# A change to a kernel

A Trainium2 kernel in raw Bass. Each change is traced through the code before it is run; then its result is given, and at the end why.

## The inputs

The reference program's inputs, by name, type and shape:

~~~text
x: float32 [6250, 256]
src: int32 [206250]
dst: int32 [206250]
L0_gnn_Wq: float32 [256, 25]
L0_gnn_bq: float32 [25]
L0_gnn_Wk: float32 [256, 25]
L0_gnn_bk: float32 [25]
L0_mix_Wq: float32 [256, 256]
L0_mix_bq: float32 [256]
L0_mix_Wk: float32 [256, 256]
L0_mix_bk: float32 [256]
L0_mix_Wv: float32 [256, 256]
L0_mix_bv: float32 [256]
L0_mix_Wo: float32 [256, 256]
L0_mix_bo: float32 [256]
L0_mix_W1: float32 [256, 1024]
L0_mix_b1: float32 [1024]
L0_mix_W2: float32 [1024, 256]
L0_mix_b2: float32 [256]
L0_mix_ln1_g: float32 [256]
L0_mix_ln1_b: float32 [256]
L0_mix_ln2_g: float32 [256]
L0_mix_ln2_b: float32 [256]
L0_ffn_router_w: float32 [8, 256]
L0_ffn_w1: float32 [8, 256, 256]
L0_ffn_b1: float32 [8, 256]
L0_ffn_w2: float32 [8, 256, 256]
L0_ffn_b2: float32 [8, 256]
~~~

## The kernel

This version passes the check below. Parts that the changes do not touch are left out, as marked.

~~~python
from contextlib import ExitStack
import numpy as np
import concourse.bass as bass
from concourse import mybir
F32 = mybir.dt.float32
BF16 = mybir.dt.bfloat16
I32 = mybir.dt.int32
U32 = mybir.dt.uint32
ALU = mybir.AluOpType
ACT = mybir.ActivationFunctionType
AX = mybir.AxisListType
P = 128
NODES, D = 6250, 256
NB = (NODES + P - 1) // P
NPAD = NB * P
LAST = NODES - (NB - 1) * P
EDGES = 206250
TPP = 13
NT = TPP * P
CH = 36
GT = 6
NG = CH // GT
# ... lines 23 to 25 left out
SM = 25
ROW = 284
C1, CQ, CW = D, D + 1, D + 1 + SM
AGG = D + 1
HEADS, HD = 8, 32
FF = 1024
FC = FF // P
# ... lines 33 to 38 stand in the diff
R_END = 6 * D
R_BK, R_BV, R_BQK = 0, D, 2 * D
# ... lines 41 to 48 stand in the diff
def chain_of(eng, signal, step, fence=None):
    semaphore, per = signal
    count = [0]
    def tick(ins):
# ... lines 53 to 55 left out
    def wait(n=None):
        eng.wait_ge(semaphore, at(signal, step, count[0] if n is None else n))
    def link(ins, hold=False):
        tick(ins)
        wait()
        if hold:
            fence()
# ... lines 63 to 65 left out
def graph_block(nc, xpad, src_t, dst_t, dst_n, rowvec, firstvec, colvec, wqk, wq, wkv, wo, w1, w2, rw, ew1, ew2, eb2, out):
    ctx = ExitStack()
    with ctx:
        def sb(name, shape, dt=F32):
            return ctx.enter_context(nc.sbuf_tensor(name, shape, dt))
        def ps(name, shape, dt=F32):
            return ctx.enter_context(nc.psum_tensor(name, shape, dt))
        def sem(name):
            return ctx.enter_context(nc.semaphore(name))
        def sig(name, per=1):
            return sem(name), per
        table = nc.dram_tensor("node_table", (NPAD, ROW), F32).ap()
        knode = nc.dram_tensor("node_keys", (NPAD, 3 * SM), BF16).ap()
# ... lines 79 to 81 left out
        flat = rows[:, :, :, :].rearrange("p a b c -> p (a b c)")
        xall = flat[:, 0:NB * D].rearrange("p (b d) -> p b d", d=D)
        o = NB * D
        t_max, t_min, t_idx, t_tmp = [flat[:, o + i * NT:o + (i + 1) * NT] for i in range(4)]
# ... lines 86 to 88 left out
        mx = sb("max_partial", [P, GT, P])
# ... lines 90 to 97 left out
        kcur = sb("block_keys", [P, 2, 3 * SM], BF16)
        own = sb("own_rows", [P, 2, ROW])
# ... lines 100 to 103 left out
        identf = sb("ident_f", [P, P])
# ... lines 105 to 110 left out
        s_wqk = sb("w_graph_qk", [P, 2, 2 * SM])
        s_wq = sb("w_mix_q", [P, 2, D])
        s_wo = sb("w_mix_o", [P, 2, D])
        s_w1 = sb("w_ff1", [P, 2, FF])
        s_w2 = sb("w_ff2", [P, FC, D])
        s_rw = sb("w_router", [P, 2, EXP])
        s_e1 = sb("w_expert1", [P, EXP, 2, D])
        s_e2 = sb("w_expert2", [P, EXP, 2, D])
        s_eb2 = sb("b_expert2", [EXP, D])
        rv = sb("row_vectors", [P, R_END])
        cv = sb("col_vectors", [P, V_END])
        bq1 = sb("bq_plus_1", [P, 2])
# ... lines 123 to 130 stand in the diff
        dn = onehot[:, 0:2 * TPP, :].rearrange("p a b -> p (a b)").bitcast(I32).rearrange("p (a b) -> p a b", b=P)
        iota_i = farm[:, 0, 0:2 * TPP, :].rearrange("p a b -> p (a b)").bitcast(I32)
        pflat = prod[:, :, :].rearrange("p a b -> p (a b)")
        qkb = pflat[:, 0:4 * SM].rearrange("p (a b) -> p a b", a=2)
        kr = pflat[:, 4 * SM:6 * SM].rearrange("p (a b) -> p a b", a=2)
        kf, qkp = pflat[:, 6 * SM:7 * SM], pflat[:, 7 * SM:8 * SM]
        kvm = sb("kv_blocks", [P, 2, P + 4])
        xd = sb("block_x", [P, 2, 2, D])
        xt = sb("xn_t", [P, 2, P])
        qm = sb("q_min", [P, 2, P])
        den = sb("attn_den", [P, 2, HEADS])
        att = sb("attn", [P, D])
        rowsum = sb("block_rows", [P, 4, D])
        y1, x1, xr, xm = [rowsum[:, i, :] for i in range(4)]
        s_wkv = rowsum[:, :, :].rearrange("p (c a) d -> p c (a d)", c=2)
        fv = xd[:, :, :, :].rearrange("p a b d -> p (a b d)")[:, 0:F_END]
        hff = sb("h_ff", [P, FC, P])
        xt0 = hff[:, 0:4, :].rearrange("p a b -> p (a b)").rearrange("p (a b) -> p a b", a=2)
# ... lines 149 to 151 left out
        rt = sb("router", [P, 4, EXP])
        rts = sb("router_small", [P, 8])
        ridx = sb("router_idx", [P, 8], U32)
        ct = sb("combine_t", [EXP, P])
        iota8 = sb("iota8", [P, EXP])
        rl = sb("inv_sum", [P, 1])
        b_t = [ps(f"bank_t{i}", [P, GT, P], BF16) for i in range(2)]
        b_s = ps("bank_scores", [P, 512])
        b_m = ps("bank_max", [P, 512])
        b_a = ps("bank_agg", [P, 512])
        b_d = [ps(f"bank_d{i}", [P, 512]) for i in range(3)]
# ... lines 163 to 171 stand in the diff
        s_blk, s_blk_w, s_ctl = sem("block_range_ready"), sem("block_range_stored"), sem("control_loaded")
        s_set = sem("dve_setup_chain")
        s_kvz, s_kvm = sem("kv_zeroed"), sem("kv_blocks_ready")
# ... lines 175 to 188 stand in the diff
                "ke": sig(f"{tag}_keys_spread", NG),
                "ku": sig(f"{tag}_keys_used", NG),
                "mx": sig(f"{tag}_max_rows_ready"),
                "mt": sig(f"{tag}_max_transposed"),
                "sh": sig(f"{tag}_shift_ready"),
                "me": sig(f"{tag}_shift_spread"),
                "eb": sig(f"{tag}_exp_bias_ready"),
                "es": sig(f"{tag}_old_scale_ready"),
                "w": sig(f"{tag}_weights_ready", NP),
                "wu": sig(f"{tag}_weights_used", NP),
                "agg": sig(f"{tag}_aggregate_ready"),
# ... lines 200 to 207 stand in the diff
        d_out = sem("d_out_stored")
        (d_t1, d_xt, d_q, d_qm, d_qe, d_qphi, d_at, d_att, d_t2, d_attT, d_o, d_x1, d_t3, d_x1T) = [
            sig("d_" + n) for n in ("xn_transposed", "xn_t_ready", "q_ready", "qmin_ready", "qexp_ready", "qphi_ready",
# ... lines 211 to 218 left out
        d_eh, d_eg, d_ey, d_eu = [sig("d_" + n, EXP // 2) for n in ("expert_h_ready", "expert_gelu_ready",
                                                                   "expert_y_ready", "expert_y_used")]
        d_chain = sig("d_dve_chain", D_CHAIN)
        b_sig = sig("block_base_moved")
# ... lines 223 to 238 stand in the diff
            step(NB - 1, 0, (NB - 1) // 2, after=False, masks_ahead=False)
            last(NB - 1, 0, (NB - 1) // 2)
        def in_order(*parts):
            for stage in ORDER:
# ... lines 243 to 245 left out
        def further_chunks(eng, block, body, counter):
            more = eng.value_load(ctl[0:1, bass.ds(block + P, 1)], min_val=0, max_val=NT // CH)
            with eng.If(more > 0):
                with eng.Fori(0, more) as c:
                    k = eng.snap(counter, min_val=0, max_val=NB * NT // CH)
                    eng.drain().then_inc(v_meet, 1)
                    eng.wait_ge(v_meet, k * 10 + 5)
                    fence(eng)
                    body(k, c)
                    eng.drain().then_inc(v_meet, 1)
                    eng.wait_ge(v_meet, k * 10 + 10)
                    fence(eng)
                    eng.reg_add(counter, counter, 1)
        block = ctx.enter_context(nc.Block())
# ... lines 260 to 285 stand in the diff
            def load_edges(s, place, G, extra=0):
                lo = sp.value_load(ctl[0:1, bass.ds(s, 1)], min_val=0, max_val=EDGES // P)
                tile = nc.s_assert_within(lo + extra, 0, NT - CH, skip_runtime_bounds_check_because=(
                    "a chunk starts at one of its block's tiles, before the padding"))
                sp.dma_start(src_i[:, place, :], src_t[:, bass.ds(tile, CH)]).then_inc(G["idx"][place], 16)
                sp.dma_start(dst_i[:, place, :], dst_t[:, bass.ds(tile, CH)]).then_inc(G["idx"][place], 16)
            def load(s, par, first=False):
                if not first:
                    sp.wait_ge(M["eb"][0], at(M["eb"], s - 2))
                    fence(sp)
                load_edges(s, par, M)
            def load_keys(s, par):
                sp.dma_start(kcur[:, par, :], knode[bass.ds(s * P, P), :]).then_inc(M["key"][par], 16)
            def load_own(s, par, first=False):
                if not first:
                    sp.wait_ge(M["agg"][0], at(M["agg"], s - 2))
                    fence(sp)
                sp.dma_start(own[:, par, :], table[bass.ds(s * P, P), :]).then_inc(M["own"][par], 16)
            def load_x(b, par):
                sp.dma_start(xd[:, par, 0, :], xpad[bass.ds(b * P, P), :]).then_inc(d_x[par], 16)
                sp.dma_start(xd[:, par, 1, :], table[bass.ds(b * P, P), 0:D]).then_inc(d_x[par], 16)
            def more(s, par):
                def body(k, c):
                    load_edges(s, 2, V, (c + 1) * CH)
                further_chunks(sp, s, body, counter)
            def store(b):
                sp.wait_ge(d_eu[0], at(d_eu, b))
                fence(sp)
                sp.dma_start(out[bass.ds(b * P, P), :], res[:, :]).then_inc(d_out, 16)
            def step(s, par, ahead=True, nxt=True):
                if ahead:
                    load(s + 2, par)
                more(s, par)
                if ahead:
                    load_keys(s + 2, par)
                    load_own(s + 2, par)
                store(s - 1)
                if nxt:
                    load_x(s + 1, 1 - par)
# ... lines 325 to 333 left out
            with sp.Fori(0, (NB - 3) // 2) as i:
                step(i * 2 + 1, 1)
                step(i * 2 + 2, 0)
            step(NB - 2, 1, ahead=False)
            step(NB - 1, 0, ahead=False, nxt=False)
            store(NB - 1)
            sp.wait_ge(d_out, 16 * NB)
        @block.gpsimd
        def _(pool):
            nc.gpsimd.iota(iota_i[:, :], pattern=[[1, NT]], base=0, channel_multiplier=0).then_inc(s_pool, 1)
            nc.gpsimd.iota(coli[:, 0:1], pattern=[[0, 1]], base=0, channel_multiplier=P).then_inc(s_pool, 1)
            nc.gpsimd.memset(identf[:, :], 0.0).then_inc(s_pool, 1)
            pool.wait_ge(s_pool, 3)
            nc.gpsimd.affine_select(out=identf[:, :], in_=identf[:, :], compare_op=ALU.not_equal, fill=1.0, base=0,
                                    pattern=[[-1, P]], channel_multiplier=1).then_inc(s_pool, 1)
# ... lines 349 to 356 stand in the diff
                    if free is not None:
                        free((g * GT + GT + PT - 1) // PT)
                    for j in range(g * GT, (g + 1) * GT):
                        nc.gpsimd.indirect_dma_start(
                            out=rows[:, par, j, :], out_offset=None, in_=table,
                            in_offset=bass.IndirectOffsetOnAxis(ap=src_i[:, place, j:j + 1], axis=0),
                        ).then_inc(G["gat"][place][g], 16)
            def gather(s, par, h, first=False):
                pool.wait_ge(M["idx"][par], h * 32 + 32)
                fence(pool)
                def free(q):
                    pool.wait_ge(M["wu"][0], at(M["wu"], s - 2, q))
                    fence(pool)
                gather_chunk(par, par, M, None if first else free)
            def more(s, par):
                def body(k, c):
                    pool.wait_ge(V["idx"][2], k * 32 + 32)
                    fence(pool)
                    gather_chunk(par, 2, V)
# ... lines 376 to 378 left out
            with pool.Fori(0, (NB - 3) // 2) as i:
# ... lines 380 to 383 left out
            more(NB - 3, 0)
            gather(NB - 1, 0, (NB - 1) // 2)
            more(NB - 2, 1)
# ... lines 387 to 410 stand in the diff
            def onehots(s, G, g):
                act.wait_ge(G["tr"][0], at(G["tr"], s, g + 1))
                nc.scalar.activation(onehot[:, g * GT:(g + 1) * GT, :], b_t[g % 2][:, :, :], ACT.Identity,
                                     bias=1.0, scale=1.0 / BIG).then_inc(G["oh"][0], 1)
            def weights(s, par, G, q, first=False):
                if q == 0:
                    act.wait_ge(G["eb"][0], at(G["eb"], s))
                    nc.scalar.activation(sm[:, par, 5:6], sm[:, par, 4:5], ACT.Exp).then_inc(G["es"][0], 1)
                if q >= RING:
                    act.wait_ge(G["wu"][0], at(G["wu"], s, q - RING + 1))
                elif not first:
                    act.wait_ge(G["wu"][0], at(G["wu"], s - 1, NP - RING + q + 1))
                for j in range(q * PT, (q + 1) * PT):
                    ins = nc.scalar.activation(wgt[:, j % (RING * PT), :], farm[:, par, j, :], ACT.Exp,
                                               bias=ebias[:, par, j:j + 1])
                ins.then_inc(G["w"][0], 1)
            def front_parts(f):
                return {f"t{g}": (lambda g=g: onehots(f, M, g)) for g in range(NG)}
            def weight_parts(s, par, first):
                return {f"w{q}": (lambda q=q: weights(s, par, M, q, first)) for q in range(NP)}
            flat2 = lambda t: t[:, :, :].rearrange("p a b -> p (a b)")
            def dense_parts(b):
                def evac(dst, src, ready, done):
                    act.wait_ge(ready[0], at(ready, b))
                    nc.scalar.activation(dst, src, ACT.Copy).then_inc(done[0], 1)
                def phi():
                    act.wait_ge(d_qm[0], at(d_qm, b))
                    nc.scalar.activation(flat2(qm), flat2(qm), ACT.Exp).then_inc(d_qe[0], 1)
# ... lines 439 to 448 left out
                def gelu(p):
                    act.wait_ge(d_eh[0], at(d_eh, b, p + 1))
                    for e in range(2):
                        for m in range(2):
                            c = V_EB1 + (2 * p + e) * 2 + m
                            ins = nc.scalar.activation(hex_[:, p % 2, e, m, :],
                                                       b_d[1 + p % 2][:, (2 * e + m) * P:(2 * e + m + 1) * P],
                                                       ACT.Gelu, bias=cv[:, c:c + 1])
                    ins.then_inc(d_eg[0], 1)
                turned = lambda ready, done: (lambda: evac(flat2(xt), b_d[0][:, 0:D], ready, done))
                return {
                    "xt": turned(d_t1, d_xt), "q": phi, "attT": turned(d_t2, d_attT), "x1T": turned(d_t3, d_x1T),
                    "f1a": lambda: relu(0), "f1b": lambda: relu(1), "xmT": turned(d_t4, d_xmT), "lg": router,
                    "h0": lambda: gelu(0), "h1": lambda: gelu(1), "h2": lambda: gelu(2), "h3": lambda: gelu(3),
                    "cT": lambda: evac(ct[:, :], b_m[0:EXP, 256:256 + P], d_ct, d_ctT),
                }
            def more(s, par):
                def body(k, c):
                    for g in range(NG):
                        onehots(k, V, g)
                    for q in range(NP):
                        weights(k, par, V, q, first=True)
                further_chunks(act, s, body, counter)
            def step(s, par, h, dense=True, after=True, masks_ahead=True):
                in_order(weight_parts(s, par, not dense), dense_parts(s - 1) if dense else {},
                         front_parts(s + 1) if after else {})
                more(s, par)
            pipeline(act, lambda s, par, h: in_order(front_parts(s)), step, lambda b, par, h: in_order(dense_parts(b)))
        @block.tensor
# ... lines 478 to 506 stand in the diff
            pe.wait_ge(s_ctl, 16)
            def turn_mask(s, par, G, g):
                pe.wait_ge(G["far"][0], at(G["far"], s, g + 1))
                if g >= 2:
                    pe.wait_ge(G["oh"][0], at(G["oh"], s, g - 1))
                for j in range(GT):
                    ins = pe.transpose(b_t[g % 2][:, j, :], farm[:, par, g * GT + j, :], identb[:, :])
                ins.then_inc(G["tr"][0], 1)
            def keys(s, par, G, g):
# ... lines 516 to 518 left out
                for j in range(GT):
                    ins = pe.matmul(b_s[:, j * 3 * SM:(j + 1) * 3 * SM], onehot[:, g * GT + j, :], kcur[:, par, :],
                                    start=True, stop=True)
                ins.then_inc(G["ke"][0], 1)
            def turn_max(s, G):
                pe.wait_ge(G["mx"][0], at(G["mx"], s))
                pe.transpose(b_m[:, 0:P], mxr[:, :], identf[:, :]).then_inc(G["mt"][0], 1)
            def spread_max(s, G):
# ... lines 527 to 529 left out
                ins.then_inc(G["me"][0], 1)
            def front_parts(f, par, h):
                def first_keys():
                    pe.wait_ge(M["key"][par], h * 16 + 16)
                    keys(f, par, M, 0)
                parts = {f"t{g}": (lambda g=g: turn_mask(f, par, M, g)) for g in range(NG)}
                parts.update({f"k{g}": (lambda g=g: keys(f, par, M, g)) for g in range(1, NG)})
                parts.update({"k0": first_keys, "mt": lambda: turn_max(f, M), "me": lambda: spread_max(f, M)})
# ... lines 538 to 541 left out
                    ins = pe.matmul(b_a[:, 0:AGG], wgt[:, j % (RING * PT), :], rows[:, par, j, 0:AGG],
                                    start=(j == 0), stop=(j == CH - 1))
                ins.then_inc(G["wu"][0], 1)
            def aggregate_parts(s, par, first):
# ... lines 546 to 551 stand in the diff
                return parts
            def dense_parts(b, par, h, merged):
                def transpose2(src, ready, done):
                    pe.wait_ge(*ready)
                    for c in range(2):
                        ins = pe.transpose(b_d[0][:, c * P:(c + 1) * P], src[:, c * P:(c + 1) * P], identf[:, :])
# ... lines 558 to 564 stand in the diff
                    for m in range(2):
                        for c in range(2):
                            ins = pe.matmul(b_d[1][:, m * P:(m + 1) * P], s_wq[:, c, m * P:(m + 1) * P], xt[:, c, :],
                                            start=(c == 0), stop=(c == 1))
                    ins.then_inc(d_q[0], 1)
                def p_att():
                    pe.wait_ge(d_qphi[0], at(d_qphi, b))
                    for c in range(2):
                        ins = pe.matmul(b_d[2][:, c * (P + 4):(c + 1) * (P + 4)], qm[:, c, :], kvm[:, c, :],
                                        start=True, stop=True)
                    ins.then_inc(d_at[0], 1)
                def p_t2():
                    transpose2(att, (d_att[0], at(d_att, b)), d_t2)
                def p_o():
                    pe.wait_ge(d_attT[0], at(d_attT, b))
                    for c in range(2):
                        ins = pe.matmul(b_d[1][:, 0:D], xt[:, c, :], s_wo[:, c, :], start=(c == 0), stop=(c == 1))
# ... lines 582 to 584 left out
                def p_f1(half):
                    if half == 0:
                        pe.wait_ge(d_x1T[0], at(d_x1T, b))
                    for m in range(4 * half, 4 * half + 4):
                        for c in range(2):
                            ins = pe.matmul(b_d[1 + half][:, m % 4 * P:(m % 4 + 1) * P], s_w1[:, c, m * P:(m + 1) * P],
                                            xt[:, c, :], start=(c == 0), stop=(c == 1))
# ... lines 592 to 615 left out
                def outputs(p):
# ... lines 617 to 619 left out
                    elif p == 1:
                        pe.wait_ge(M["agg"][0], at(M["agg"], merged))
                    else:
                        pe.wait_ge(d_eu[0], at(d_eu, b, p - 1))
# ... lines 624 to 628 left out
                def p_ct():
                    pe.wait_ge(d_cb[0], at(d_cb, b))
                    pe.transpose(b_m[0:EXP, 256:256 + P], rt[:, 1, :], identf[:, :]).then_inc(d_ct[0], 1)
                def p_b2():
                    pe.wait_ge(d_ctT[0], at(d_ctT, b))
                    pe.matmul(b_m[:, 256:512], ct[:, :], s_eb2[:, :], start=True, stop=True).then_inc(d_cb2[0], 1)
                parts = {f"h{p}": (lambda p=p: hidden(p)) for p in range(EXP // 2)}
                parts.update({f"y{p}": (lambda p=p: outputs(p)) for p in range(EXP // 2)})
                parts.update({"xt": p_t1, "q": p_q, "att": p_att, "attT": p_t2, "o": p_o, "x1T": p_t3,
                              "f1a": lambda: p_f1(0), "f1b": lambda: p_f1(1), "f2": p_f2, "xmT": p_t4, "lg": p_logits,
                              "cT": p_ct, "cb2": p_b2})
                return parts
            def more(s, par):
                def body(k, c):
                    for g in range(NG):
                        turn_mask(k, par, V, g)
                        if g >= 1:
                            keys(k, par, V, g - 1)
                    keys(k, par, V, NG - 1)
                    turn_max(k, V)
                    spread_max(k, V)
                    for q in range(NP):
                        aggregate(k, par, V, q)
                further_chunks(pe, s, body, counter)
            def step(s, par, h, dense=True, after=True, masks_ahead=True):
                in_order(aggregate_parts(s, par, not dense),
                         dense_parts(s - 1, 1 - par, h if par == 1 else h - 1, s) if dense else {},
                         front_parts(s + 1, 1 - par, h + 1 if par == 1 else h) if after else {})
                more(s, par)
            pipeline(pe, lambda s, par, h: in_order(front_parts(s, par, h)), step,
                     lambda b, par, h: in_order(dense_parts(b, par, h, b)))
        @block.vector
        def _(dve):
# ... lines 662 to 672 stand in the diff
            dve.wait_ge(s_pool, 4)
            v.tensor_copy(iota_b[:, :], iota_i[:, 0:P])
            v.tensor_copy(iota8[:, :], iota_i[:, 0:EXP])
            v.tensor_copy(identb[:, :], identf[:, :])
            v.tensor_copy(t_idx, iota_i[:, :])
# ... lines 678 to 683 stand in the diff
            link(v.tensor_reduce(cols[:, 2:3], t_tmp, AX.X, ALU.max))
            link(v.tensor_scalar(cols[:, 3:4], cols[:, 2:3], -1.0, float(NT), ALU.mult, ALU.add))
            link(v.tensor_scalar(t_tmp, t_idx, 1.0, None, ALU.add))
            link(v.scalar_tensor_tensor(t_tmp, t_min, cols[:, 1:2], t_tmp, ALU.is_le, ALU.mult))
            link(v.tensor_reduce(cols[:, 4:5], t_tmp, AX.X, ALU.max))
            link(v.tensor_scalar(cols[:, 3:4], cols[:, 3:4], float(EDGES // P), None, ALU.min))
            link(v.tensor_tensor(cols[:, 5:6], cols[:, 4:5], cols[:, 3:4], ALU.subtract))
            link(v.tensor_scalar(chunk_steps[:, :], chunk_steps[:, :], cols[:, 5:6], None, ALU.is_lt))
# ... lines 692 to 700 stand in the diff
            v.tensor_tensor(t1, s_(1), s_(4), ALU.add)
            v.tensor_tensor(t2, s_(1), s_(4), ALU.subtract)
            link(v.tensor_tensor(var, s_(2), s_(5), ALU.add))
            v.tensor_scalar(mean, t1, 0.5, None, ALU.mult)
            link(v.tensor_tensor(t2, t2, t2, ALU.mult))
            link(v.tensor_scalar(t2, t2, 0.25, EPS, ALU.mult, ALU.add))
            link(v.scalar_tensor_tensor(var, var, 1.0 / D, t2, ALU.mult, ALU.add))
            def inv_sqrt(y, x, t):
                link(v.tensor_scalar(y.bitcast(I32), x.bitcast(I32), -0.5, float(0x5f3759df), ALU.mult, ALU.add))
                for _ in range(4):
                    link(v.tensor_tensor(t, y, y, ALU.mult))
                    link(v.tensor_tensor(t, t, x, ALU.mult))
                    link(v.tensor_scalar(t, t, -0.5, 1.5, ALU.mult, ALU.add))
# ... lines 714 to 727 stand in the diff
                link(v.tensor_tensor(kb[:, par, :], kv_ps[par][:, 0:D], fv[:, R_BK:R_BK + D], ALU.add))
                v.tensor_scalar(km[:, par, :], kb[:, par, :], 0.0, None, ALU.min).then_inc(f_km[0], 1)
                v.tensor_tensor(vaug[:, par, :, 0:P], kv_ps[par][:, D:2 * D].rearrange("p (c n) -> p c n", c=2),
# ... lines 731 to 752 stand in the diff
                    r = slice(HD * q, HD * (q + 1))
                    v.tensor_copy(kvm[r, c, r], kva_ps[r, c, r])
                    ins = v.tensor_copy(kvm[r, c, P + q:P + q + 1], kva_ps[r, c, P:P + 1])
# ... lines 756 to 760 left out
            def masks(s, par, place, seen, G, replaced=None):
                _, _, link, close = chain_of(dve, G["loc"], s)
                dve.wait_ge(G["idx"][place], seen)
                if G is M and not (isinstance(s, int) and s == 0):
                    dve.wait_ge(M["far"][0], at(M["far"], s - 1))
                b = 0 if G is M else 1
                link(v.tensor_scalar(dloc[:, :], dst_i[:, place, :], base[:, b:b + 1], None, ALU.subtract))
                link(v.tensor_scalar(base[:, b:b + 1], base[:, b:b + 1], float(P) if G is M else 0.0, None, ALU.add))
                close()
                for g in range(NG):
                    if replaced is not None:
                        dve.wait_ge(M["w"][0], at(M["w"], replaced, (g * GT + GT + PT - 1) // PT))
# ... lines 773 to 782 left out
            def graph_front(s, par, place, h, G, start_cols, own_loaded=None):
                tick, wait, link, close = chain_of(dve, G["chain"], s)
                c = lambda i: sm[:, par, i:i + 1]
                def scores(g):
                    dve.wait_ge(G["ke"][0], at(G["ke"], s, g + 1))
                    dve.wait_ge(G["gat"][place][g], h * (GT * 16) + GT * 16)
                    v.tensor_tensor(
# ... lines 790 to 792 left out
                        ALU.mult).then_inc(G["ku"][0], 1)
# ... lines 794 to 803 left out
                def greatest():
                    wait()
                    v.tensor_reduce(mxr[:, :], mx[:, :, :].rearrange("p k n -> p n k"), AX.X, ALU.max).then_inc(G["mx"][0], 1)
                def shift():
                    if own_loaded is not None:
                        dve.wait_ge(own_loaded, h * 16 + 16)
                    dve.wait_ge(G["mt"][0], at(G["mt"], s))
# ... lines 811 to 818 left out
                def bias():
                    dve.wait_ge(G["me"][0], at(G["me"], s))
                    spread = b_m[:, P:P + 2 * CH].rearrange("p (j a) -> p j a", a=2)
                    link(v.tensor_tensor(ebias[:, par, :], score[:, :], spread[:, :, 0], ALU.subtract))
                    v.tensor_tensor(ebias[:, par, :], ebias[:, par, :], spread[:, :, 1], ALU.subtract).then_inc(G["eb"][0], 1)
# ... lines 824 to 835 left out
            def more(s, par, restore):
                def body(k, c):
# ... lines 838 to 840 left out
                    if restore:
                        dve.wait_ge(V["agg"][0], at(V["agg"], k))
# ... lines 843 to 848 left out
                dve.wait_ge(M["agg"][0], at(M["agg"], s))
                v.tensor_scalar(base[:, 1:2], base[:, 1:2], float(P), None, ALU.add).then_inc(b_sig[0], 1)
                dve.wait_ge(b_sig[0], at(b_sig, s))
# ... lines 852 to 867 left out
            def dense_parts(b, par, h, mask):
                tick, wait, link, close = chain_of(dve, d_chain, b, lambda: fence(dve))
# ... lines 870 to 900 left out
                def norm_1():
                    dve.wait_ge(d_o[0], at(d_o, b))
                    link(v.tensor_tensor(y1, b_d[1][:, 0:D], y1, ALU.add))
                    layer_norm(link, x1, y1, 0, rv[:, R_G1:R_G1 + D], rv[:, R_B1:R_B1 + D]).then_inc(d_x1[0], 1)
# ... lines 905 to 916 left out
                def logits():
                    dve.wait_ge(d_lg[0], at(d_lg, b))
                    v.tensor_reduce(rts[:, 0:1], b_d[0][:, 0:EXP], AX.X, ALU.max, negate=True).then_inc(d_nm[0], 1)
                def router():
# ... lines 921 to 932 left out
                    v.tensor_tensor(rt[:, 1, :], rt[:, 0, :], rt[:, 2, :], ALU.add).then_inc(d_cb[0], 1)
                    finish(mask)
                    dve.wait_ge(d_cb[0], at(d_cb, b))
                def add_experts(p):
# ... lines 937 to 939 left out
                    for e in range(2):
                        i = 2 * p + e
                        dst = res[:, :] if i == EXP - 1 else xr
# ... lines 943 to 945 left out
                    ins.then_inc(d_eu[0], 1)
                    dve.wait_ge(d_eu[0], at(d_eu, b, p + 1))
# ... lines 948 to 960 left out
            def step(s, par, h, dense=True, after=True, masks_ahead=True):
                ahead = masks(s + 2, par, par, (h + 2) * 32, M, s) if masks_ahead else iter(())
                merge = {"mg": lambda: graph_merge(s, par, M, own[:, par, 0:AGG])}
                scores = front(s + 1, 1 - par, h + 1 if par == 1 else h) if after else {}
                if dense:
                    in_order(dense_parts(s - 1, 1 - par, h if par == 1 else h - 1, ahead), merge, scores)
                else:
                    in_order(merge, scores)
                    finish(ahead)
                more(s, par, masks_ahead)
            pipeline(dve, front_alone, step, lambda b, par, h: in_order(dense_parts(b, par, h, iter(()))))
def kernel(**inputs):
# ... lines 973 to 978 left out
    dst = np.concatenate([g["dst"], edges])
    src = np.concatenate([g["src"], np.zeros_like(edges)])
# ... lines 981 to 1009 left out
~~~

## The check

Each version is built for the chip and then run in the instruction-level simulator with its race detector on. The run must end, and the outputs must be finite and agree with the reference within bounds. A version can fail by a data race, a semaphore race, a deadlock, NaN or inf, wrong values, a read of memory that it has not written, or a refusal by the build. The simulator fills memory that was never written with NaN and refuses most reads of bytes that still belong to an earlier tile.

## Change 1, to the kernel above

~~~diff
--- before.py
+++ after.py
@@ -33,6 +33,7 @@
 EXP = 8
 EPS = 1e-5
 D_CHAIN = 61
+XC = 7
 BIG = float(2.0 ** 100)
 FAR = 1 << 14
 R_BO, R_G1, R_B1, R_G2, R_B2, R_F2 = [D * i for i in range(6)]
@@ -41,8 +42,8 @@
 F_END = R_BQK + 2 * SM
 V_BQ, V_FB1, V_EB1 = 0, 2, 2 + FC
 V_END = V_EB1 + 2 * EXP
-ORDER = """xt t0 w0 q t1 w1 qphi att k0 a0 w2 attT k1 a1 w3 o w4 t2 a2 w5 a3 w6 a4 w7 x1T f1a f1b k2 t3 f2 a5 w8 a6 a7 a8
-           k3 t4 mg xmT lg h0 rt k4 h1 t5 cT y0 h2 cb2 k5 y1 mx h3 mt y2 me y3""".split()
+ORDER = """xt t0 q w0 t1 w1 k0 a0 qphi att w2 a1 attT k1 w3 o w4 t2 a2 w5 a3 w6 a4 w7 x1T t3 k2 f1a f1b k3 t4 f2 a5 w8
+           a6 a7 a8 k4 t5 mg xmT lg h0 rt k5 h1 cT y0 h2 mx cb2 y1 h3 mt y2 me y3""".split()
 def at(signal, step, n=None):
     _, per = signal
     return step * per + (per if n is None else n)
@@ -123,8 +124,8 @@
         o += 4 * NT
         st = flat[:, o:o + 6 * NB].rearrange("p (b s) -> p b s", s=6)
         lnm = flat[:, o + 6 * NB:o + 12 * NB].rearrange("p (s b) -> p s b", s=6)
-        nrow = flat[:, o + 12 * NB:o + 12 * NB + 2 * ROW].rearrange("p (a c) -> p a c", a=2)
-        krow = sb("node_key_parts", [P, 2, 3 * SM], BF16)
+        nrow = t_max[:, 0:4 * ROW].rearrange("p (a c) -> p a c", a=4)
+        krow = sb("node_key_parts", [P, 4, 3 * SM], BF16)
         wflat = wgt[:, :, :].rearrange("p a b -> p (a b)")
         kb, km, kphi = [wflat[:, i * 2 * D:(i + 1) * 2 * D].rearrange("p (a b) -> p a b", a=2) for i in range(3)]
         vaug = mx[:, :, :].rearrange("p a b -> p (a b)")[:, 0:4 * (P + 1)].rearrange("p (a b c) -> p a b c", a=2, b=2)
@@ -163,9 +164,9 @@
         b_y = [b_d[0], b_a]
         tr_ps = [b_s, b_m]
         kv_ps = [b_d[0], b_d[1]]
-        qk_ps = [b_d[2][:, 0:2 * SM], b_d[2][:, 64:64 + 2 * SM]]
+        qk_ps = [b_d[2][:, 0:2 * SM], b_t[0][:, :, :].rearrange("p a b -> p (a b)").bitcast(F32)[:, 0:2 * SM]]
         kva_ps = b_a[:, 0:2 * (P + 1)].rearrange("p (c n) -> p c n", c=2)
-        s_wload, s_xload, s_dn = sem("weights_loaded"), sem("x_loaded"), sem("dst_tiles_loaded")
+        s_fload, s_wload, s_xload, s_dn = sem("first_weights_loaded"), sem("weights_loaded"), [sem(f"x_loaded{i}") for i in range(XC)], sem("dst_tiles_loaded")
         s_const = sem("constants_ready")
         s_pool = sem("pool_constants_ready")
         s_rng_w, s_rng_r, s_trng = sem("tile_range_stored"), sem("tile_range_loaded"), sem("tile_range_ready")
@@ -175,14 +176,14 @@
         f_xn, f_tr, f_xt, f_kv = sig("f_xn_ready"), sig("f_transposed"), sig("f_xt_ready"), sig("f_kv_ready")
         f_km, f_ke, f_kphi, f_acc = sig("f_kmin_ready"), sig("f_kexp_ready"), sig("f_kphi_ready"), sig("f_kv_added")
         f_qkb, f_q, f_row = sig("f_qk_biased"), sig("f_q_ready"), sig("f_row_ready")
-        f_st = [sem("f_rows_stored0"), sem("f_rows_stored1")]
+        f_st = [sem(f"f_rows_stored{i}") for i in range(4)]
         f_chain = sig("f_dve_chain", 7)
-        def graph_signals(tag):
+        def graph_signals(tag, places):
             return {
-                "idx": [sem(f"{tag}_edges_loaded{i}") for i in range(3)],
-                "key": [sem(f"{tag}_keys_loaded{i}") for i in range(2)],
-                "own": [sem(f"{tag}_own_loaded{i}") for i in range(2)],
-                "gat": [[sem(f"{tag}_rows_gathered{i}_{g}") for g in range(NG)] for i in range(3)],
+                "idx": {i: sem(f"{tag}_edges_loaded{i}") for i in places},
+                "key": {i: sem(f"{tag}_keys_loaded{i}") for i in places},
+                "own": {i: sem(f"{tag}_own_loaded{i}") for i in places},
+                "gat": {i: [sem(f"{tag}_rows_gathered{i}_{g}") for g in range(NG)] for i in places},
                 "far": sig(f"{tag}_far_mask_ready", NG),
                 "tr": sig(f"{tag}_mask_transposed", NG),
                 "oh": sig(f"{tag}_onehot_ready", NG),
@@ -200,8 +201,8 @@
                 "chain": sig(f"{tag}_dve_chain", 2 * NG + 7),
                 "loc": sig(f"{tag}_dst_local_ready", 2),
             }
-        M = graph_signals("m")
-        V = graph_signals("v")
+        M = graph_signals("m", (0, 1))
+        V = graph_signals("v", (2,))
         v_meet = sem("v_engines_meet")
         s_fence = sem("wait_carried")
         d_x = [sem("d_x_loaded0"), sem("d_x_loaded1")]
@@ -223,16 +224,26 @@
         v_again = sig("v_dst_local_restored")
         def fence(eng):
             eng.sem_inc(s_fence, 1)
-        def loop_steps(eng, first, step, last):
-            first(0, 0, 0)
-            with eng.Fori(0, (NB - 1) // 2) as i:
-                step(i * 2 + 1, 1, i)
-                step(i * 2 + 2, 0, i + 1)
-            last(NB, 1, (NB - 1) // 2)
+        def first_pass(eng, step):
+            for b in range(4):
+                step((b, b, 0))
+            with eng.Fori(1, NB // 4) as i:
+                for u in range(4):
+                    step((i * 4 + u, u, i))
+            for b in range(NB // 4 * 4, NB + 2):
+                step((b, b % 4, b // 4))
+        def back(place, k):
+            b, r, q = place
+            return b - k, (r - k) % 4, q - 1 if r < k else q
+        def exists(place, k=0):
+            b = place[0]
+            return not isinstance(b, int) or 0 <= b - k < NB
         def pipeline(eng, front, step, last):
             front(0, 0, 0)
             step(0, 0, 0, dense=False)
-            with eng.Fori(0, (NB - 3) // 2) as i:
+            step(1, 1, 0)
+            step(2, 0, 1)
+            with eng.Fori(1, (NB - 3) // 2) as i:
                 step(i * 2 + 1, 1, i)
                 step(i * 2 + 2, 0, i + 1)
             step(NB - 2, 1, (NB - 3) // 2, masks_ahead=False)
@@ -260,26 +271,36 @@
         @block.sync
         def _(sp):
             sp.dma_start(dn[:, :, :], dst_n).then_inc(s_dn, 16)
-            sp.dma_start(xall, xpad.rearrange("(b p) d -> p b d", p=P)).then_inc(s_xload, 16)
+            def load_x_part(i):
+                w = NB // XC
+                sp.dma_start(xall[:, i * w:(i + 1) * w, :],
+                             xpad[i * w * P:(i + 1) * w * P, :].rearrange("(b p) d -> p b d", p=P)).then_inc(s_xload[i], 16)
+            load_x_part(0)
+            load_x_part(1)
             sp.wait_ge(s_trng, 2)
             sp.dma_start(tile_rng[0].rearrange("(p c) -> p c", p=P), t_tmp[:, 0:TPP]).then_inc(s_rng_w, 16)
             sp.dma_start(tile_rng[1].rearrange("(p c) -> p c", p=P), t_tmp[:, TPP:2 * TPP]).then_inc(s_rng_w, 16)
+            load_x_part(2)
             sp.wait_ge(s_rng_w, 32)
             sp.dma_start(t_max, tile_rng[0:1, :].broadcast_to([P, NT])).then_inc(s_rng_r, 16)
             sp.dma_start(t_min, tile_rng[1:2, :].broadcast_to([P, NT])).then_inc(s_rng_r, 16)
+            for i in range(3, XC):
+                load_x_part(i)
             sp.wait_ge(s_blk, 1)
             sp.dma_start(blk_rng[0], coli[:, 0]).then_inc(s_blk_w, 16)
             sp.dma_start(blk_rng[1], coli[:, 1]).then_inc(s_blk_w, 16)
             sp.wait_ge(s_blk_w, 32)
             sp.dma_start(ctl[0:1, :], blk_rng.rearrange("a b -> (a b)").unsqueeze(0)).then_inc(s_ctl, 16)
-            def store_rows(b, par, h):
-                sp.wait_ge(f_row[0], at(f_row, b))
-                fence(sp)
-                sp.dma_start(table[bass.ds(b * P, P), :], nrow[:, par, :]).then_inc(f_st[par], 16)
-                sp.dma_start(knode[bass.ds(b * P, P), :], krow[:, par, :]).then_inc(f_st[par], 16)
-            loop_steps(sp, store_rows, store_rows, lambda *a: None)
-            sp.wait_ge(f_st[0], 32 * ((NB + 1) // 2))
-            sp.wait_ge(f_st[1], 32 * (NB // 2))
+            def store_rows(place):
+                b, r, _ = place
+                if exists(place):
+                    sp.wait_ge(f_row[0], at(f_row, b))
+                    fence(sp)
+                    sp.dma_start(table[bass.ds(b * P, P), :], nrow[:, r, :]).then_inc(f_st[r], 16)
+                    sp.dma_start(knode[bass.ds(b * P, P), :], krow[:, r, :]).then_inc(f_st[r], 16)
+            first_pass(sp, store_rows)
+            for r in range(4):
+                sp.wait_ge(f_st[r], 32 * len(range(r, NB, 4)))
             sp.wait_ge(s_ctl, 16)
             counter = sp.alloc_register("v_count_sp")
             sp.reg_mov(counter, 0)
@@ -349,8 +370,8 @@
             counter = pool.alloc_register("v_count_pool")
             pool.reg_mov(counter, 0)
             pool.wait_ge(s_ctl, 16)
-            pool.wait_ge(f_st[0], 32 * ((NB + 1) // 2))
-            pool.wait_ge(f_st[1], 32 * (NB // 2))
+            for r in range(4):
+                pool.wait_ge(f_st[r], 32 * len(range(r, NB, 4)))
             pool.wait_ge(s_blk, 1)
             def gather_chunk(par, place, G, free=None):
                 for g in range(NG):
@@ -387,24 +408,26 @@
             more(NB - 1, 0)
         @block.scalar
         def _(act):
-            for dst, src in ((s_wqk, wqk), (s_wkv, wkv), (fv, firstvec.broadcast_to([P, F_END])),
-                             (rv, rowvec.broadcast_to([P, R_END])), (cv, colvec),
-                             (s_wq, wq), (s_wo, wo), (s_w1, w1), (s_w2, w2), (s_rw, rw), (s_e1, ew1), (s_e2, ew2),
-                             (s_eb2, eb2)):
-                full = tuple(slice(None) for _ in dst.shape)
-                act.dma_start(dst[full], src).then_inc(s_wload, 16)
-            def f_evac(b, par, h):
-                act.wait_ge(f_tr[0], at(f_tr, b))
-                nc.scalar.activation(xt0[:, par, :], tr_ps[par][:, 0:2 * P], ACT.Copy).then_inc(f_xt[0], 1)
-            def f_phi(b, par):
-                act.wait_ge(f_qkb[0], at(f_qkb, b))
-                nc.scalar.activation(nrow[:, par, CQ:CQ + SM], qkb[:, par, 0:SM], ACT.Tanh).then_inc(f_q[0], 1)
-                act.wait_ge(f_km[0], at(f_km, b))
-                nc.scalar.activation(km[:, par, :], km[:, par, :], ACT.Exp).then_inc(f_ke[0], 1)
-            def f_step(b, par, h):
-                f_evac(b, par, h)
-                f_phi(b - 1, 1 - par)
-            loop_steps(act, f_evac, f_step, lambda b, par, h: f_phi(b - 1, 1 - par))
+            def load_weights(pairs, loaded):
+                for dst, src in pairs:
+                    full = tuple(slice(None) for _ in dst.shape)
+                    act.dma_start(dst[full], src).then_inc(loaded, 16)
+            load_weights(((s_wqk, wqk), (s_wkv, wkv), (fv, firstvec.broadcast_to([P, F_END])), (cv, colvec)), s_fload)
+            act.wait_ge(s_rng_w, 32)
+            load_weights(((rv, rowvec.broadcast_to([P, R_END])), (s_wq, wq), (s_wo, wo), (s_w1, w1), (s_w2, w2), (s_rw, rw),
+                          (s_e1, ew1), (s_e2, ew2), (s_eb2, eb2)), s_wload)
+            def f_step(place):
+                b, r, _ = place
+                if exists(place):
+                    act.wait_ge(f_tr[0], at(f_tr, b))
+                    nc.scalar.activation(xt0[:, r % 2, :], tr_ps[r % 2][:, 0:2 * P], ACT.Copy).then_inc(f_xt[0], 1)
+                if exists(place, 1):
+                    b, r, _ = back(place, 1)
+                    act.wait_ge(f_qkb[0], at(f_qkb, b))
+                    nc.scalar.activation(nrow[:, r, CQ:CQ + SM], qkb[:, r % 2, 0:SM], ACT.Tanh).then_inc(f_q[0], 1)
+                    act.wait_ge(f_km[0], at(f_km, b))
+                    nc.scalar.activation(km[:, r % 2, :], km[:, r % 2, :], ACT.Exp).then_inc(f_ke[0], 1)
+            first_pass(act, f_step)
             counter = act.alloc_register("v_count_act")
             act.reg_mov(counter, 0)
             act.wait_ge(s_ctl, 16)
@@ -478,29 +501,36 @@
         def _(pe):
             pe.wait_ge(s_const, 1)
             pe.matmul(b_a[:, 0:2 * (P + 1)], zero[:, 0:P], zero, start=True, stop=False, skip_group_check=True)
-            def f_tr_kv(b, par, acc_prev):
+            def f_transpose(place):
+                b, r, _ = place
                 pe.wait_ge(f_xn[0], at(f_xn, b))
                 for c in range(2):
-                    ins = pe.transpose(tr_ps[par][:, c * P:(c + 1) * P], nrow[:, par, c * P:(c + 1) * P], identf[:, :])
+                    ins = pe.transpose(tr_ps[r % 2][:, c * P:(c + 1) * P], nrow[:, r, c * P:(c + 1) * P], identf[:, :])
                 ins.then_inc(f_tr[0], 1)
-                if acc_prev is not None:
-                    f_sum(*acc_prev)
+            def f_products(place):
+                b, r, _ = place
                 pe.wait_ge(f_xt[0], at(f_xt, b))
+                par = r % 2
                 for c in range(2):
                     pe.matmul(kv_ps[par][:, :], xt0[:, par, c * P:(c + 1) * P], s_wkv[:, c, :], start=(c == 0), stop=(c == 1))
                 for c in range(2):
                     ins = pe.matmul(qk_ps[par], xt0[:, par, c * P:(c + 1) * P], s_wqk[:, c, :], start=(c == 0), stop=(c == 1))
                 ins.then_inc(f_kv[0], 1)
-            def f_sum(b, par, n=P):
+            def f_sum(place):
+                b, r, _ = place
+                n = LAST if isinstance(b, int) and b == NB - 1 else P
                 pe.wait_ge(f_kphi[0], at(f_kphi, b))
                 for c in range(2):
-                    ins = pe.matmul(kva_ps[:, c, :], kphi[0:n, par, c * P:(c + 1) * P], vaug[0:n, par, c, :],
+                    ins = pe.matmul(kva_ps[:, c, :], kphi[0:n, r % 2, c * P:(c + 1) * P], vaug[0:n, r % 2, c, :],
                                     start=False, stop=(n < P), skip_group_check=True)
                 ins.then_inc(f_acc[0], 1)
-            pe.wait_ge(s_wload, 16 * 13)
-            loop_steps(pe, lambda b, par, h: f_tr_kv(b, par, None),
-                       lambda b, par, h: f_tr_kv(b, par, (b - 1, 1 - par)),
-                       lambda b, par, h: f_sum(b - 1, 1 - par, LAST))
+            def f_step(place):
+                for k, part in enumerate((f_transpose, f_products, f_sum)):
+                    if exists(place, k):
+                        part(back(place, k))
+            pe.wait_ge(s_fload, 16 * 4)
+            first_pass(pe, f_step)
+            pe.wait_ge(s_wload, 16 * 9)
             pe.wait_ge(s_kvm, 1)
             counter = pe.alloc_register("v_count_pe")
             pe.reg_mov(counter, 0)
@@ -546,6 +576,8 @@
                 def first_group():
                     if not first:
                         pe.wait_ge(M["agg"][0], at(M["agg"], s - 1))
+                    if not first:
+                        pe.wait_ge(b_sig[0], at(b_sig, s - 1))
                     aggregate(s, par, M, 0)
                 parts = {f"a{q}": (lambda q=q: aggregate(s, par, M, q)) for q in range(1, NP)}
                 parts["a0"] = first_group
@@ -558,7 +590,7 @@
                     ins.then_inc(done[0], 1)
                 def p_t1():
                     if not (isinstance(b, int) and b == 0):
-                        pe.wait_ge(d_eu[0], at(d_eu, b - 1))
+                        pe.wait_ge(d_eu[0], at(d_eu, b - 1, EXP // 2 - 1))
                     transpose2(xd[:, par, 1, :], (d_x[par], h * 32 + 32), d_t1)
                 def p_q():
                     pe.wait_ge(d_xt[0], at(d_xt, b))
@@ -662,11 +694,14 @@
             v = nc.vector
             _, _, link, _ = chain_of(dve, (s_set, 0), 0)
             v.memset(zero, 0.0).then_inc(s_const, 1)
-            link(v.memset(nrow[:, :, :], 0.0))
-            v.memset(nrow[:, :, C1:C1 + 1], 1.0)
             v.memset(vaug[:, :, :, P:P + 1], 1.0)
             v.memset(kvm[:, :, :], 0.0)
             v.memset(base[:, :], 0.0)
+            def statistics(i):
+                dve.wait_ge(s_xload[i], 16)
+                for b in range(i * NB // XC, (i + 1) * NB // XC):
+                    ins = v.bn_stats(st[:, b, :], xall[:, b, :])
+                return ins
             dve.wait_ge(s_dn, 16)
             v.tensor_reduce(t_tmp[:, 0:TPP], dn[:, :, :], AX.X, ALU.max).then_inc(s_trng, 1)
             v.tensor_reduce(t_tmp[:, TPP:2 * TPP], dn[:, :, :], AX.X, ALU.min).then_inc(s_trng, 1)
@@ -678,6 +713,8 @@
             v.tensor_scalar(cols[:, 0:1], coli[:, 0:1], 1.0, None, ALU.mult)
             v.tensor_scalar(cols[:, 1:2], coli[:, 0:1], float(P - 1), None, ALU.add)
             link(v.tensor_scalar(chunk_steps[:, :], iota_i[:, 0:48], float(CH), float(CH), ALU.mult, ALU.add))
+            for i in range(3):
+                statistics(i)
             dve.wait_ge(s_rng_r, 32)
             link(v.tensor_scalar(t_tmp, t_idx, -1.0, float(NT), ALU.mult, ALU.add))
             link(v.scalar_tensor_tensor(t_tmp, t_max, cols[:, 0:1], t_tmp, ALU.is_ge, ALU.mult))
@@ -692,9 +729,10 @@
             link(v.tensor_reduce(cols[:, 6:7], chunk_steps[:, :], AX.X, ALU.add))
             v.tensor_copy(coli[:, 0:1], cols[:, 3:4])
             v.tensor_copy(coli[:, 1:2], cols[:, 6:7]).then_inc(s_blk, 1)
-            dve.wait_ge(s_xload, 16)
-            for b in range(NB):
-                ins = v.bn_stats(st[:, b, :], xall[:, b, :])
+            link(v.memset(nrow[:, :, :], 0.0))
+            v.memset(nrow[:, :, C1:C1 + 1], 1.0)
+            for i in range(3, XC):
+                ins = statistics(i)
             link(ins)
             mean, var, rstd, nmr, t1, t2 = [lnm[:, i, :] for i in range(6)]
             s_ = lambda i: st[:, :, i]
@@ -714,14 +752,17 @@
                     link(v.tensor_tensor(y, y, t, ALU.mult))
             inv_sqrt(rstd, var, t1)
             link(v.scalar_tensor_tensor(nmr, mean, -1.0, rstd, ALU.mult, ALU.mult))
-            dve.wait_ge(s_wload, 16 * 13)
+            dve.wait_ge(s_fload, 16 * 4)
             link(v.tensor_scalar(bq1[:, :], cv[:, V_BQ:V_BQ + 2], 1.0, None, ALU.add))
-            def f_norm(b, par, h, first=False):
-                if not (isinstance(b, int) and b == 0) and not first:
-                    dve.wait_ge(f_st[par], h * 32)
-                v.tensor_scalar(nrow[:, par, 0:D], xall[:, b, :], rstd[:, bass.ds(b, 1)], nmr[:, bass.ds(b, 1)],
+            def f_norm(place):
+                b, r, q = place
+                if not (isinstance(b, int) and b < 4):
+                    dve.wait_ge(f_st[r], q * 32)
+                v.tensor_scalar(nrow[:, r, 0:D], xall[:, b, :], rstd[:, bass.ds(b, 1)], nmr[:, bass.ds(b, 1)],
                                 ALU.mult, ALU.add).then_inc(f_xn[0], 1)
-            def f_rest(b, par):
+            def f_rest(place):
+                b, r, _ = place
+                par = r % 2
                 tick, wait, link, close = chain_of(dve, f_chain, b)
                 dve.wait_ge(f_kv[0], at(f_kv, b))
                 v.tensor_tensor(qkb[:, par, :], qk_ps[par], fv[:, R_BQK:R_BQK + 2 * SM], ALU.add).then_inc(f_qkb[0], 1)
@@ -731,22 +772,25 @@
                                 fv[:, R_BV:R_BV + D].rearrange("p (c n) -> p c n", c=2), ALU.add)
                 dve.wait_ge(f_qkb[0], at(f_qkb, b))
                 link(v.tensor_scalar(kf[:, :], qkb[:, par, SM:2 * SM], 1.0 / 5.0, None, ALU.mult))
-                link(v.tensor_copy(krow[:, par, 0:SM], kf[:, :]))
-                link(v.tensor_tensor(kr[:, 0, :], kf[:, :], krow[:, par, 0:SM], ALU.subtract))
-                link(v.tensor_copy(krow[:, par, SM:2 * SM], kr[:, 0, :]))
-                link(v.tensor_tensor(kr[:, 1, :], kr[:, 0, :], krow[:, par, SM:2 * SM], ALU.subtract))
-                v.tensor_copy(krow[:, par, 2 * SM:3 * SM], kr[:, 1, :])
+                link(v.tensor_copy(krow[:, r, 0:SM], kf[:, :]))
+                link(v.tensor_tensor(kr[:, 0, :], kf[:, :], krow[:, r, 0:SM], ALU.subtract))
+                link(v.tensor_copy(krow[:, r, SM:2 * SM], kr[:, 0, :]))
+                link(v.tensor_tensor(kr[:, 1, :], kr[:, 0, :], krow[:, r, SM:2 * SM], ALU.subtract))
+                v.tensor_copy(krow[:, r, 2 * SM:3 * SM], kr[:, 1, :])
                 dve.wait_ge(f_q[0], at(f_q, b))
-                link(v.tensor_tensor(qkp[:, :], nrow[:, par, CQ:CQ + SM], kf[:, :], ALU.mult))
-                v.tensor_reduce(nrow[:, par, CW:CW + 1], qkp[:, :], AX.X, ALU.add).then_inc(f_row[0], 1)
+                link(v.tensor_tensor(qkp[:, :], nrow[:, r, CQ:CQ + SM], kf[:, :], ALU.mult))
+                v.tensor_reduce(nrow[:, r, CW:CW + 1], qkp[:, :], AX.X, ALU.add).then_inc(f_row[0], 1)
                 dve.wait_ge(f_ke[0], at(f_ke, b))
                 v.scalar_tensor_tensor(kphi[:, par, :], kb[:, par, :], 1.0, km[:, par, :], ALU.add,
                                        ALU.max).then_inc(f_kphi[0], 1)
                 close()
-            def f_step(b, par, h):
-                f_norm(b, par, h)
-                f_rest(b - 1, 1 - par)
-            loop_steps(dve, f_norm, f_step, lambda b, par, h: f_rest(b - 1, 1 - par))
+            def f_step(place):
+                if exists(place):
+                    f_norm(place)
+                if exists(place, 1):
+                    f_rest(back(place, 1))
+            first_pass(dve, f_step)
+            dve.wait_ge(s_wload, 16 * 9)
             dve.wait_ge(f_acc[0], at(f_acc, NB - 1))
             for c in range(2):
                 for q in range(4):
~~~

### Trace

1. Hunks in order.
- `XC = 7`; `ORDER` reshuffled.
- `nrow` moves onto `t_max[:, 0:4*ROW]` with 4 slots; `krow` gets 4 slots.
- `qk_ps[1]` moves into bank `b_t[0]`, viewed as F32; new `s_fload`, seven `s_xload`.
- Four `f_st`; graph semaphores become dicts by place (M: 0, 1; V: 2).
- `first_pass`, `back`, `exists` replace `loop_steps`; `pipeline` peels steps 1 and 2.
- Sync: x in seven parts, stores by slot `r`. Pool: waits on four `f_st`.
- Act: weight loads split 4 + 9; `f_step` on slots.
- PE: first pass becomes transpose(b), products(b-1), sum(b-2); new `b_sig` wait; `p_t1` waits for `d_eu` count 3 in place of 4.
- DVE: `nrow` memsets moved, `statistics` split, `s_fload`/`s_wload` waits, slots `r`.

2. Sizes and counts. NB = 49, NT = 1664, 49/7 = 7 blocks per x part; 4·284 = 1136 ≤ 1664. `s_fload` has 4 DMAs (64), `s_wload` 9 (144), matching the waits. `b_t[0]` is 768 bf16 = 384 fp32, and 50 are used; the matmul writes fp32 at the bank start. Semaphores: +1, +6, +2; M drops 1 + 6, V drops 2 + 1 + 1 + 12, so the total falls. `first_pass` covers b = 0..3, 4..47, then 48, 49, 50. `f_st` totals: 13·32 = 416 for r = 0, 384 for the others. At b = 48, q = 12 waits 384, the twelve earlier stores of slot 0. `f_sum` of block 48 comes at place 50 with an int b, so `n = LAST` = 106. `pipeline` still runs 0, 1, 2, 3..46, 47, 48. All printed V lookups use key 2.

3. Does `nrow` on `t_max` clobber live data? `t_max` is loaded under `s_rng_r`, waited by DVE, and read by the linked `scalar_tensor_tensor(t_tmp, t_max, ...)`; the memset comes several links later. `link(v.memset(nrow...))` precedes the ones-column memset, and `link(ins)` after the statistics follows it. Pool's gathers into `rows` start after all `f_st` totals. `s_trng`/`s_rng_w`/`s_rng_r` form no cycle: act's new `wait_ge(s_rng_w, 32)` depends only on DVE's two reduces and sync's stores. Closed.

4. First-pass cycle? DVE: norm(b), rest(b-1). PE: T(b), P(b-1), S(b-2). Act: evac(b), phi(b-1). rest(b-1) needs P(b-1), which needs T(b) (norm(b), issued earlier) and evac(b-1). phi(b-1) needs `f_qkb`, `f_km` from rest(b-1), issued before rest waits on `f_q`, `f_ke`. S(b-2) needs `f_kphi(b-2)` from the previous DVE step. No deadlock.

5. First-pass overwrites, run at b = 6.
- T(6) writes `tr_ps[0]`, read by evac(4). P(4) earlier waited `f_xt(4)`. Ordered.
- evac(6) writes `xt0[:, 0]`, read by P(4). It waits `f_tr(6)`; matmuls complete in program order according to the Trainium skill, TensorE: Matmul & The Clock Gate, so P(4) is done.
- P(5) writes `kv_ps[1]`, `qk_ps[1]`, read by rest(3). S(3) waited `f_kphi(3)`, and T(6) waited `f_xn(6)`. Ordered. The two `qk_ps` now lie in different banks, so P(6) and rest(5) cannot collide.
- rest(5) writes `vaug[:, 1]`, `kphi[:, 1]`, read by S(3). It waits `f_kv(5)`; PE order is S(3), T(6), P(5). Ordered.
- `nrow[:, r]`, `krow[:, r]`: norm(6) waits `f_st[2] >= 32`, the store of block 2; Tanh(6) and rest(6) come after it through `f_xn`.

6. Split weights. `fv` lies in `xd`, `s_wkv` in `rowsum`; both are in the `s_fload` group and are used after that wait on PE and DVE. Act reads `cv` in `gelu` after PE signals. `rv` and the dense weights are read after `s_wload` waits placed after `first_pass`. Nothing in the printed first pass reads the second group.

7. `p_t1` wait on `d_eu`. EXP//2 = 4, so for b = 1 the wait falls from 4 to 3. `transpose2` writes `b_d[0][:, 0:256]`. `b_y = [b_d[0], b_a]`; the lines of `outputs` and `add_experts` that index `b_y` are left out. With the alternation that the waits suggest (p = 1 waits `M["agg"]`, the reader of `b_a`), p = 2 is the last user of `b_d[0]`, and count 3 covers it. `add_experts(3)` of the previous block may now still run when PE passes `xt`.

8. What the old count 4 also covered. a0 writes `b_a` with `start=(j == 0)` while `add_experts(3)` reads it. The new `pe.wait_ge(b_sig, at(b_sig, s-1))` covers this: DVE's `more(s-1)` increments `b_sig` after `in_order`, where y3 ends with `dve.wait_ge(d_eu, at(d_eu, b, 4))`. `q` now precedes a0 and writes `b_d[1]`, last read by `gelu(2)`; `turned` for `xt` is later on act and `p_q` waits `d_xt`. The act write to `xt` follows T on PE, later than `hidden`. `b_d[2]` (att) was read by `gelu(3)`, also earlier on act than `d_xt`. t0 writes `b_t[0]`, read by `onehots(g=4)`, before act's h3 gelu, which y3 on PE follows. k0 writes `b_s`; its waits (516 to 518) are left out.

9. Peeled steps and semaphore values. With s−1 as an int at steps 1 and 2, `b == 0` tests in `p_t1` now fire for b = 0; `b_sig` at s = 1 waits 1, raised once by `more(0)`. A wait for `d_eu` count 3 is met only by `add_experts(2)`; the fourth increment follows DVE's own wait on 3, but it is not ordered after PE's wait. It only raises the value, and count 3 still implies y2 was read.

10. `ORDER` for cycles, with 9 groups (w0..w8). All entries are present: t0–5, k0–5, w0–8, a0–8, dense names. `turn_mask(g)` waits `oh(g-1)`, from act's t(g−2), earlier. k(g) follows t(g): k0 after t1, k1, k2 after t3, k3 before t4, k4 before t5, k5 after t5. Each a(q) follows w(q). w(q) waits a(q−RING): w2 after a0, w3 after a1, w4 after a1 but before a2, w7 before a5, w8 after a5, so RING ≥ 3 is needed; the old order had w4 before a2 too. t(g) needs `far` from masks built in the previous step. mx follows k5, mt follows mx, me follows mt.

11. Shared `b_m`. mt writes `b_m[:, 0:P]`; cT, cb2 use 256:512 of the same bank. Old: cb2, y1, mx, mt. New: mx, cb2, y1, h3, mt. PE's mt waits only `G["mx"]`, which DVE now raises before its cb2 part and before `add_experts(1)`. If DVE reads `b_m[:, 256:512]` at cb2 or in the expert adds, the old order put that read before mx, hence before mt; in the new one nothing printed does. PE's y1 waits `M["agg"]`, h3 waits are left out, and y2's `d_eu` wait comes after mt. `p_b2`'s result in PSUM must be read by DVE or act; act's parts have no cb2, so DVE reads it, after `d_cb2`. y0 precedes cb2 in `ORDER`, so the read is at cb2 or later, i.e. after mx. The transpose in mt and that read touch one bank on all quadrants with different columns, which the Trainium skill, PSUM — Partial Sum Buffer, counts as a collision. PE's chain cb2 → y1 → h3 → mt carries printed waits on `d_ctT` (in `p_b2`), `agg` (mg, earlier) and `G["mx"]` only; h3 could wait on act's gelu(1), not on DVE's later parts. The reading line is in 948 to 960 or 937 to 945, left out.

12. Weighing. The first pass, loads and counts close on printed lines, and no deadlock appears. The one open place is step 11: moving mx ahead of cb2 removes the ordering between DVE's read of the bias result in `b_m` and PE's transpose into the same bank. This is expected to be reported as a PSUM bank race in step 1 of the pipeline. An unprinted wait in `hidden(3)` on DVE progress would close it, which leaves a fair chance of a pass.

Verdict before the run: it fails with a data race (chance of passing: 40 in 100).

### Result

The version failed with a data race.

~~~text
PsumBankConflict: PSUM bank conflict (core 0): PE WRITE(bank_max) and the earlier DVE READ(bank_max) both use PSUM bank 3, partitions 0-31, and nothing orders them: the earlier instruction is DVE instruction #1196 and engine PE is only synchronized with DVE instructions through #1195.
Prior Instruction I-9338 : DVE TensorTensor wait:S[d_combine_b2_ready]>=1 out=[dt.float32@block_rows_set+512:[[1024, 128], [1, 256]]] in=[dt.float32@bank_max_set+256:[[512, 128], [1, 256]], dt.float32@block_rows_set+512:[[1024, 128], [1, 256]]] op=AluOpType.add  update:S[d_dve_chain]++1
Current Instruction I-4771 :  PE Matmult wait:S[m_max_rows_ready]>=3 out=[dt.float32@bank_max_set:[[512, 128], [1, 128]]] in=[dt.float32@ident_f_set:[[128, 128], [1, 128]], dt.float32@max_rows_set:[[128, 128], [1, 128]]] start_tensor_calc=True stop_tensor_calc=True is_transpose=True tile_size=(128, 128) tile_position=(0, 0)  update:S[m_max_transposed]++1
~~~

## Trying a fix

Step 11 found it: `mx` is DVE #1195, and the `d_combine_b2_ready` add, #1196, reads `bank_max` columns 256 to 511 behind it; `turn_max` waits only for `m_max_rows_ready`. The repair puts `mx` back behind `cb2` and `y1`, wherever between them the left-out read stands.

~~~diff
--- before.py
+++ after.py
@@ -44,5 +44,5 @@
 V_END = V_EB1 + 2 * EXP
 ORDER = """xt t0 q w0 t1 w1 k0 a0 qphi att w2 a1 attT k1 w3 o w4 t2 a2 w5 a3 w6 a4 w7 x1T t3 k2 f1a f1b k3 t4 f2 a5 w8
-           a6 a7 a8 k4 t5 mg xmT lg h0 rt k5 h1 cT y0 h2 mx cb2 y1 h3 mt y2 me y3""".split()
+           a6 a7 a8 k4 t5 mg xmT lg h0 rt k5 h1 cT y0 h2 cb2 y1 mx h3 mt y2 me y3""".split()
 def at(signal, step, n=None):
     _, per = signal
~~~

With `mx` behind `cb2` and `y1`, its increment follows the DVE read of `b_m`, so PE's existing wait in `turn_max` orders the transpose after it. No count changes, `k5` still precedes `mx`, and PE's `y1` needs only the earlier merge, so no cycle appears. The risk is a fault hidden behind this one, such as the count of 3 in `p_t1` or the early `q`, whose readers are partly left out; the printed orderings make that less likely. Chance of passing: 85 in 100.

The patched version passed the check.

The run confirms that the reported conflict is gone, in the simulator and not on a chip. The patch cures it by taking back the early `mx`; the rest of the change stays. `mx` between `cb2` and `y1` would likely do, if the left-out read is in `cb2`. The forecast's "`y1` needs only the earlier merge" guesses: lines of `outputs` are left out. No run tested the count of 3 in `p_t1` alone.

## Why change 1 failed

The rule, from the message and the Trainium skill, PSUM — Partial Sum Buffer: two engines need ordering per bank × quadrant, even on disjoint columns. Before the change, `cb2` ahead of `mx` on DVE's in-order queue protected these lines. On a chip (not run), an overlap in time raises a collision error and can give the reader wrong data, as that page states.

The trace in hindsight. Step 11 decided it by the right cause, and step 12 named the right pipeline step. One clause in step 11 is false: "or in the expert adds, the old order put that read before mx"; only `y0` and `y1` preceded `mx`, while `y2` and `y3` followed it. Step 11 inferred a DVE reader whose line is left out; the message confirms it. Step 12's doubt is settled: no unprinted wait in `h3` orders it. Steps 7 and 8 rested on the unprinted `b_y` indexing and the waits of `keys`; the patched version keeps that code and the simulator raised nothing. Step 8's "`q` now precedes a0" is wrong about "now": `q` preceded `a0` in the old order too. Step 10's "k1, k2 after t3" is wrong for `k1`, which follows `t1` and precedes `t2` and `t3`; its claim that k(g) follows t(g) still holds.

To carry over. When a change reorders stages in a shared schedule, list the PSUM banks that more than one stage uses, at whatever columns, and check that every two accesses by different engines to one bank × quadrant are still ordered, by a semaphore or by a chain of waits and queue order. Here it was enough that the PE write's semaphore was raised after DVE's read.
